# A change to a kernel

A Trainium2 kernel in raw Bass. Each change is traced through the code before it is run; then its result is given, and at the end why.

## The inputs

The reference program's inputs, by name, type and shape:

~~~text
L0_attn_x: float32 [4, 512, 256]
L0_attn_Wx: float32 [512, 256]
L0_attn_Wz: float32 [512, 256]
L0_attn_WB: float32 [8192, 256]
L0_attn_WC: float32 [8192, 256]
L0_attn_Wdt: float32 [64, 256]
L0_attn_Wlam: float32 [64, 256]
L0_attn_Wth: float32 [4096, 256]
L0_attn_A_log: float32 [64]
L0_attn_Bn_w: float32 [128]
L0_attn_Cn_w: float32 [128]
L0_attn_B_bias: float32 [64, 128]
L0_attn_C_bias: float32 [64, 128]
L0_attn_Wout: float32 [256, 512]
L0_ffn_Wr: float32 [64, 256]
L0_ffn_Wg: float32 [64, 256, 96]
L0_ffn_Wu: float32 [64, 256, 96]
L0_ffn_Wd: float32 [64, 96, 256]
~~~

## The kernel

This version passes the check below. Parts that the changes do not touch are left out, as marked.

~~~python
from contextlib import ExitStack, nullcontext
import numpy as np
import concourse.bass as bass
from concourse import mybir
F32 = mybir.dt.float32
F32R = mybir.dt.float32r
I32, U32 = mybir.dt.int32, mybir.dt.uint32
ALU = mybir.AluOpType
ACT = mybir.ActivationFunctionType
AX_X = mybir.AxisListType.X
P = 128
BATCH, SEQ, D = 4, 512, 256
SG = 2
KD = D // P
NE, NI, TOPK = 64, 96, 8
TT = SEQ // P
# ... lines 17 to 25 left out
NH, HP, NS = 64, 8, 128
NP = NH // 2
CL = 64
NC = SEQ // CL
DIN = NH * HP
KI = DIN // P
UN = 4
PW = 2 * HP
ROWW = 2 * SEQ + 32 * NC
BCW, THW = 4 * KD * P, KD * P
# ... lines 36 to 38 left out
TWO_PI = 6.283185
class Signal:
    def __init__(self, every, ctx, nc, name, ahead=0, unit=1):
        self.sem, self.first, self.unit = ctx.enter_context(nc.semaphore(name)), 1 + ahead, unit
        every.append(self)
    def at(self, n):
        return n * self.unit + self.first
def split_matmul(e, dst, pairs, start, stop):
    n, c, ins = len(pairs) * 3, 0, None
    for (ah, al), (mh, ml) in pairs:
        for a, m in ((ah, mh), (al, mh), (ah, ml)):
            ins = e.matmul(dst, a, m, start=start and c == 0, stop=stop and c == n - 1,
                           skip_group_check=not (start and stop))
            c += 1
    return ins
def build(nc, x_in, w_gu, w_down, w_router, w_att, w_x, w_z, w_dtl, w_dth, a_log, w_out, bias_in, norm_w_in,
          rank_in, ident_in, cst_in, out):
    with ExitStack() as ctx:
        signals = []
        def ev(name, ahead=0):
            return Signal(signals, ctx, nc, name, ahead)
        def arr(name):
            return Signal(signals, ctx, nc, name, unit=16)
        def soft(name):
# ... lines 63 to 69 stand in the diff
        xh, xl = sb("xh", [P, KD, SEQ], F32R), sb("xl", [P, KD, SEQ], F32R)
        xc, sq = sb("xc", [P, KD, SEQ]), sb("sq", [P, KD, SEQ])
        std, rstd = sb("std", [P, TT]), sb("rstd", [P, TT])
        eps_ln, eps_nm, magic, half_pi = (sb(n, [P, 1]) for n in ("eps_ln", "eps_nm", "magic", "half_pi"))
        mean_w = sb("mean_w", [P, P])
        ident = sb("ident", [P, P])
# ... lines 76 to 78 left out
        for n, w in (("shift_mask", SEQ), ("diag_mask", CL), ("last_row", 1), ("head_mask", 4),
# ... lines 80 to 85 left out
        before, every = sb("before", [P, P], F32R), sb("every", [P, P], F32R)
# ... lines 87 to 127 left out
        xd, yd = (nc.dram_tensor(n, [SLOTS, D], F32, kind="Internal").ap() for n in ("xd", "yd"))
        watt_dram = nc.dram_tensor("watt_dram", [NP, P, 2, ATW], F32R, kind="Internal").ap().bitcast(F32)
        attn_ctx = ctx
        sb = sb_in(attn_ctx)
# ... lines 132 to 138 stand in the diff
        x1 = sb("x1", [P, NH, TT, HP])
        rho = sb("rho", [P, NH, TT])
        x1p = [sb(f"x1p{i}", [P, P]) for i in range(4)]
        xwp = [sb(f"xwp{i}", [P, P]) for i in range(2)]
        st_in = bank[7][:, 256:512]
        st = sb("st", [P, 32 * NC])
        ysb = sb("ysb", [P, TT, DIN])
        decay_t = sb("decay_t", [P, NC, NP, 2])
        dt_bc, al_bc = ([sb(f"{n}{i}", [P, SEQ]) for i in range(2)] for n in ("dt_bc", "al_bc"))
        end_bc = [sb(f"end_bc{i}", [P, 32 * NC]) for i in range(4)]
        rr_bc = [sb(f"rr_bc{i}", [P, 4, SEQ]) for i in range(2)]
        wb, th = ([sb(f"{n}{i}", [P, 2, w], F32R) for i in range(2)] for n, w in (("wb", BCW), ("th", THW)))
# ... lines 151 to 154 left out
        wz_sb = xbc[0][:, 0:KD, :]
        wo_sb = xbc[0][:, KD:, :].rearrange("p a b -> p (a b)").rearrange("p (f m) -> p f m", f=KI)
        wdtl_sb = xbc[2][:, 0, 0:KD * 2 * NH].rearrange("p (k n) -> p k n", k=KD)
        wdth_sb = xbc[2][:, 1, 0:KD * NH].rearrange("p (k n) -> p k n", k=KD)
        neg_a = sb("neg_a", [NH, 1])
        bias = sb("bias", [P, NP, 4])
        norm_w = sb("norm_w", [P, 4])
        stdr = decay_t[0:36, :, :, :].rearrange("p k q a -> p (k q a)")
        rc_in, rc = sb("rc_in", [P, 32]), sb("rc", [P, 32])
        dks = [xc[:, i, :] for i in range(2)]
        m1, own = sq[:, 0, :], sq[:, 1, :]
# ... lines 166 to 172 stand in the diff
        alpha0 = rot[0][0:NH, 2, :]
        dect = rot[0][0:NH, 3, :]
        hrow = rot[1][0:NH, 0:3, :].rearrange("p a b -> p (a b)")[:, 0:ROWW]
        dtk = tmp[:, 0, :].rearrange("p (s t n) -> p s t n", s=2, t=TT)
# ... lines 177 to 181 left out
        silu_z = [sq4[:, f, :] for f in range(KI)]
        gated = rot[1]
        row_dram = nc.dram_tensor("row_dram", [NP, 2, ROWW], F32, kind="Internal").ap()
# ... lines 185 to 235 left out
        def layernorm_dve(e, r, streams, b=None):
# ... lines 237 to 245 left out
            for r, x, xc, sq, xn, h, l, std, rstd, mb, vb in runs:
                e.wait_ge(e_rb.sem, e_rb.at(r + 1))
                for k in range(KD):
                    e.tensor_tensor(xn[:, k, 0:SEQ], xc[:, k, :], mb[:, :], ALU.mult).then_inc(e_xn.sem, 1)
            for r, x, xc, sq, xn, h, l, std, rstd, mb, vb in runs if b is not None else ():
                for k in range(KD):
                    e.wait_ge(e_xh.sem, e_xh.at(KD * b + k + 1))
                    e.tensor_tensor(l[:, k, :], xn[:, k, 0:SEQ], h[:, k, :].bitcast(F32), ALU.subtract).then_inc(e_xl.sem, 1)
        def layernorm_act(e, r, streams, b=None):
            runs = [(r + i, x) + LN_TILES[i] for i, x in enumerate(streams)]
            for r, x, xc, sq, xn, h, l, std, rstd, mb, vb in runs:
                e.wait_ge(e_xc.sem, e_xc.at(r + 1))
                e.activation(sq[:, :, :], xc[:, :, :], ACT.Square).then_inc(e_sq.sem, 1)
            for r, x, xc, sq, xn, h, l, std, rstd, mb, vb in runs:
                e.wait_ge(e_var.sem, e_var.at(r + 1))
                e.activation(std[:, :], vb[:, 0:TT], ACT.Sqrt, bias=eps_ln[:, 0:1]).then_inc(e_std.sem, 1)
            for r, x, xc, sq, xn, h, l, std, rstd, mb, vb in runs if b is not None else ():
                for k in range(KD):
                    e.wait_ge(e_xn.sem, e_xn.at(KD * r + k + 1))
                    e.activation(h[:, k, :], xn[:, k, 0:SEQ], ACT.Copy).then_inc(e_xh.sem, 1)
# ... lines 266 to 272 left out
        def route_pe(e, g, h, r):
# ... lines 274 to 301 left out
            e.transpose(rowb, ecol[:, 0:1], ident[:, :]).then_inc(e_row.sem, 1)
        def route_act(e, g, h, r):
# ... lines 304 to 306 left out
            for p in range(4):
                e.wait_ge(e_xtT.sem, e_xtT.at(4 * g + p + 1))
                e.activation(xt[h][:, 2 * p:2 * p + 2, :].rearrange("p t d -> p (t d)"), xtb[p][:, :], ACT.Copy).then_inc(e_xt.sem, 1)
# ... lines 310 to 597 left out
        def blocks_sp(e, c):
# ... lines 599 to 616 left out
            def load_down(n, v):
                if B + n >= NWD:
                    e.wait_ge(e_dn.sem, e_dn.at(B + n - NWD + 1))
                e.dma_start(wd[n % NWD][:, :], w_down[v] if isinstance(v, int) else w_down[bass.ds(v, 1), :, :].rearrange("a i d -> (a i) d")).then_inc(a_wd[n % NWD].sem, 16)
# ... lines 621 to 692 left out
        gathers = lambda b: isinstance(b, int)
# ... lines 694 to 698 left out
        def gather_turn_pool(e, b, n, q, j):
# ... lines 700 to 702 left out
            e.indirect_dma_start(ykq[:, :], None, yd, bass.IndirectOffsetOnAxis(ic[j % 2][:, 0:1], 0)).then_inc(a_gk.sem, 16)
        def gather_turn_dve(e, b, n, q, it, j):
            tile = bass.ds(it >> 1, 1) if not isinstance(it, int) else slice(it >> 1, (it >> 1) + 1)
            w = w8[:, :, :].rearrange("p t k -> p (t k)")
            c = RT * TOPK + b * NP + q
            w = w[:, c:c + 1] if isinstance(c, int) else w[:, bass.ds(c, 1)]
            acc = acc4[:, tile, :].rearrange("p a d -> p (a d)")
            e.wait_ge(e_az.sem, e_az.at(b + 1))
            e.wait_ge(a_gk.sem, a_gk.at(n + 1))
            e.nop(nofuse=True)
            e.scalar_tensor_tensor(acc, ykq[:, :], w, acc, ALU.mult, ALU.add).then_inc(e_gc.sem, 1)
# ... lines 714 to 725 left out
        def stage_act(e, b, n, q, it, j):
# ... lines 727 to 729 left out
            e.activation(stage[j % 2][:, :], keep[:, bass.ds(tile, 1), :].rearrange("p a d -> p (a d)"), ACT.Copy).then_inc(e_xst.sem, 1)
        def scatter_turn_pool(e, b, n, q, it, j):
# ... lines 732 to 736 left out
            e.indirect_dma_start(xd[0:NRB * P, :], bass.IndirectOffsetOnAxis(ic[j % 2][:, 0:1], 0), stage[j % 2][:, :], None).then_inc(a_sp[j % 2].sem, 16)
# ... lines 738 to 755 left out
        e_th, e_tu, e_cum = ev("e_th", 1), ev("e_tu"), ev("e_cum")
        e_rnd, e_nfr, e_afr, e_cs = ev("e_rnd"), ev("e_nfr"), ev("e_afr"), ev("e_cs")
        e_xb, e_xcc = ev("e_xb"), ev("e_xcc", 2)
        e_t, e_R, e_D, e_xw, e_xp = ev("e_t", 6), ev("e_R"), ev("e_D"), ev("e_xw"), ev("e_xp")
        e_G, e_M, e_bte, e_bt = ev("e_G"), ev("e_M", 1), ev("e_bte"), ev("e_bt", 4)
        e_S, e_sm, e_H, e_Y, e_yev = ev("e_S", 1), ev("e_sm"), ev("e_H", 2), ev("e_Y", 3), ev("e_yev")
        e_pj, e_X, e_ssm, e_sr = ev("e_pj", 4), ev("e_X", 2), ev("e_ssm", 1), ev("e_sr")
        e_rl, e_p1, e_p2, e_p3, e_p4, e_p5, e_pc = (ev(n) for n in "e_rl e_p1 e_p2 e_p3 e_p4 e_p5 e_pc".split())
        e_z, e_sz, e_yT, e_gt, e_o = (ev(n) for n in "e_z e_sz e_yT e_gt e_o".split())
        W = [bank[4], bank[5], bank[6], bank[7]]
        XBANK = [bank[0], bank[1]]
# ... lines 767 to 773 stand in the diff
                for k in range(KD):
                    ins = e.matmul(xbanks[t][:, :], xn[:, k, t * P:(t + 1) * P], wx_sb[:, k, :], start=k == 0, stop=k == KD - 1)
                ins.then_inc(e_p2.sem, 1)
            e.wait_ge(a_aw.sem, a_aw.at(6 * (b + 1)))
            for k in range(KD):
                ins = e.matmul(W[0][0:NH, :], wdth_sb[:, k, :], xn[:, k, 0:SEQ], start=k == 0, stop=k == KD - 1)
# ... lines 780 to 786 left out
            first = None if is_first(b) else (b - 1) * (NP // 2) + 1
# ... lines 788 to 808 left out
        def prep_act(e, b):
# ... lines 810 to 813 left out
            parts = ((sp_e[0:NH, 0, :], W[0][0:NH, :]), (tok(sp_e, 1), steps_of(0)), (tok(sp_e, 2), steps_of(1)))
# ... lines 815 to 823 left out
            e.activation(tm(sp_e), tm(sp_e), ACT.Exp, scale=-1.0).then_inc(e_pc.sem, 1)
# ... lines 825 to 827 left out
            e.activation(neg_a[:, :], neg_a[:, :], ACT.Copy, scale=-1.0).then_inc(e_pc.sem, 1)
# ... lines 829 to 834 left out
            e.activation(alpha, dth, ACT.Exp, scale=neg_a[:, 0:1]).then_inc(e_pc.sem, 1)
# ... lines 836 to 840 left out
            e.activation(decay_t[CL:P, :, :, :], src, ACT.Copy).then_inc(e_p3.sem, 1)
# ... lines 842 to 850 left out
        def prep_dve(e, b):
# ... lines 852 to 873 left out
            e.scalar_tensor_tensor(dth, W[0][0:NH, :], 0.0, sp_l[0:NH, 0, :], ALU.max, ALU.add).then_inc(e_p6.sem, 1)
# ... lines 875 to 887 left out
            e.tensor_copy(end_rows[:, :, 1:NC], ends.unsqueeze(1).to_broadcast([NH, 32, NC - 1])).then_inc(e_p4.sem, 1)
# ... lines 889 to 896 left out
            wide = lambda a, t: a[:, t, :].unsqueeze(2).to_broadcast([P, NH, HP])
            for t in range(TT):
                if t == 2 and is_first(b):
                    wb_low_dve(e, 2, 0)
                if t == 2:
                    R_dve(e, b * (NP // 2))
                e.wait_ge(e_p2.sem, e_p2.at(TT * b + t + 1))
                src = xbanks[t][:, :].rearrange("p (n d) -> p n d", n=NH)
                ins = e.tensor_tensor(x1[:, :, t, :], src, wide(coef, t), ALU.mult)
# ... lines 906 to 912 stand in the diff
                e.wait_ge(e_wbs.sem, e_wbs.at(q))
                e.nop(nofuse=True)
                e.dma_start(wb_raw[:, :], pair_of(w_att, q)[:, 0:BCW]).then_inc(a_wbr.sem, 16)
            else:
                e.dma_start(wb[j % 2][:, :, :].bitcast(F32), pair_of(watt_dram, q)[:, :, 0:BCW]).then_inc(a_wb[j % 2].sem, 16)
# ... lines 918 to 924 left out
        def wb_store_sp(e, q, j):
            e.wait_ge(e_wbs.sem, e_wbs.at(q + 1))
            e.nop(nofuse=True)
            e.dma_start(pair_of(watt_dram, q)[:, :, 0:BCW], wb[j % 2][:, :, :].bitcast(F32)).then_inc(a_wst[j % 2].sem, 16)
# ... lines 929 to 932 left out
        def wb_high_act(e, q, j, stored):
            e.wait_ge(a_wbr.sem, a_wbr.at(q + 1))
            e.nop(nofuse=True)
            if stored is not None:
                e.wait_ge(e_pj.sem, e_pj.at(4 * (q - 1)))
# ... lines 938 to 940 left out
            e.activation(wb[j % 2][:, 0, :], wb_raw[:, :], ACT.Copy).then_inc(e_wbh.sem, 1)
        def wb_low_dve(e, q, j):
            e.wait_ge(e_wbh.sem, e_wbh.at(q + 1))
            e.tensor_tensor(wb[j % 2][:, 1, :], wb_raw[:, :], wb[j % 2][:, 0, :].bitcast(F32), ALU.subtract).then_inc(e_wbs.sem, 1)
        def th_high_act(e, q, j, stored):
# ... lines 946 to 952 left out
            e.activation(th[j % 2][:, 0, :], th_raw[:, :], ACT.Copy).then_inc(e_thh.sem, 1)
# ... lines 954 to 956 left out
        def attn_load_sp(e, b):
            wb_load_sp(e, b, 0, 0)
            th_load_sp(e, b, 0, 0)
            for dst, src in ((wx_sb, w_x), (wdtl_sb, w_dtl), (wdth_sb, w_dth),
                             (bias, bias_in), (norm_w, norm_w_in), (neg_a, a_log)):
                e.dma_start(dst[:], src).then_inc(a_aw.sem, 16)
# ... lines 963 to 967 left out
        def early_sp(e, b):
# ... lines 969 to 974 left out
            else:
                for i in range(2):
                    e.wait_ge(e_pj.sem, e_pj.at(4 * (b * NP + 1 + i)))
                    e.nop(nofuse=True)
                    wb_load_sp(e, b, 2 + i, i)
        def prep_sp(e, b):
            e.wait_ge(e_p4.sem, e_p4.at(b + 1))
            e.nop(nofuse=True)
            for a in range(2):
# ... lines 984 to 986 left out
                for kp in range(2):
                    dst = row_dram[:, kp, SEQ + a * (SEQ // 2):SEQ + (a + 1) * (SEQ // 2)]
                    s4 = hrow[r, SEQ:2 * SEQ].rearrange("p (t k c) -> p t k c", t=TT, k=2)
                    e.dma_start(dst.rearrange("q (t c) -> q t c", t=TT), s4[:, :, kp, :]).then_inc(a_roww.sem, 16)
# ... lines 991 to 1001 left out
        def row_sp(e, dst, q, cols, sem):
            for a in range(2):
                src = row_dram[q] if isinstance(q, int) else row_dram[bass.ds(q, 1)].rearrange("a r w -> (a r) w")
                half = slice(CL * a, CL * a + CL)
                e.dma_start(dst[half, :], src[a:a + 1, cols].to_broadcast([CL, cols.stop - cols.start])).then_inc(sem, 16)
        def dt_sp(e, q, j):
            row_sp(e, dt_bc[j % 2], q, slice(0, SEQ), a_dt[j % 2].sem)
        def al_sp(e, q, j):
            row_sp(e, al_bc[j % 2], q, slice(SEQ, 2 * SEQ), a_al[j % 2].sem)
        def end_sp(e, q, j):
            row_sp(e, end_bc[j % 4], q, slice(2 * SEQ, ROWW), a_end[j % 4].sem)
        def T_pe(e, m, j, cnt):
            if cnt is None:
# ... lines 1015 to 1021 stand in the diff
            e.wait_ge(e_th.sem, e_th.at(m + 1))
            e.wait_ge(a_dt[j % 2].sem, a_dt[j % 2].at(2 * cnt))
            e.scalar_tensor_tensor(W[2][:, :], W[2][:, :], float(1 / (2 * np.pi)), dt_bc[j % 2][:, :], ALU.mult, ALU.mult).then_inc(e_tu.sem, 1)
            e.wait_ge(e_tu.sem, e_tu.at(m + 1))
            e.wait_ge(e_nfr.sem, e_nfr.at(m))
            e.tensor_tensor_scan(cum[:, :], ones, W[2][:, :], 0.0, ALU.mult, ALU.add).then_inc(e_cum.sem, 1)
        def T_dve2(e, m, j):
            e.wait_ge(e_rnd.sem, e_rnd.at(m + 1))
            e.wait_ge(e_cs.sem, e_cs.at(m))
            e.wait_ge(e_cum.sem, e_cum.at(m + 1))
            e.scalar_tensor_tensor(nfr[:, :], W[2][:, :], MAGIC, cum[:, :], ALU.subtract, ALU.subtract).then_inc(e_nfr.sem, 1)
        def T_act2(e, m, j):
            e.wait_ge(e_cum.sem, e_cum.at(m + 1))
            e.wait_ge(e_nfr.sem, e_nfr.at(m))
# ... lines 1036 to 1054 stand in the diff
                e.wait_ge(e_sr.sem, e_sr.at(m // 2 if isinstance(m, int) else m >> 1))
            e.wait_ge(e_X.sem, e_X.at(4 * (m + 1)))
            first = 6 - 2 * (j % 2)
            for eo in range(2):
                for ty in range(2):
# ... lines 1060 to 1077 stand in the diff
            e.activation(stdr, SSB[0:36, :], ACT.Sqrt, scale=1.0 / NS, bias=eps_nm[0:36, 0:1]).then_inc(e_sr.sem, 1)
        def R_dve(e, gm):
            e.wait_ge(a_r1.sem, a_r1.at(2 * (gm + 1)))
            e.wait_ge(a_r2.sem, a_r2.at(gm))
            e.reciprocal(rc[:, :], rc_in[:, :]).then_inc(e_rc.sem, 1)
        e_rc = ev("e_rc")
        def R_sp1(e, gm):
            e.wait_ge(e_sr.sem, e_sr.at(gm + 1))
            e.nop(nofuse=True)
            e.wait_ge(e_rc.sem, e_rc.at(gm))
            e.nop(nofuse=True)
            for ty in range(2):
                rows = stdr[32 * ty:32 * ty + 4, :].rearrange("r (c w) -> r c w", w=32)
                e.dma_start(rc_in[CL * ty:CL * ty + CL, :], rows).then_inc(a_r1.sem, 16)
        def R_sp2(e, gm, par):
            e.wait_ge(e_rc.sem, e_rc.at(gm + 1))
            e.nop(nofuse=True)
            e.dma_start(rr_dram[par].rearrange("r (c w) -> (r c) w", w=32), rc[:, :]).then_inc(a_r2.sem, 16)
        def R_sp3(e, gm, par):
            e.wait_ge(a_r2.sem, a_r2.at(gm + 1))
            e.nop(nofuse=True)
            e.wait_ge(e_xcc.sem, e_xcc.at(2 * (gm - 1)))
            e.nop(nofuse=True)
            for a in range(2):
                src = rr_dram[par].rearrange("(g a) t -> a g t", a=2)[a:a + 1]
                e.dma_start(rr_bc[par][CL * a:CL * a + CL, :, :], src.to_broadcast([CL, 4, SEQ])).then_inc(a_rr[par].sem, 16)
# ... lines 1104 to 1107 left out
        def F_dve1(e, n, j, cnt):
            e.wait_ge(e_X.sem, e_X.at(4 * (n + 1)))
            par = (j // 2) % 2
            if j % 2 == 0:
                e.wait_ge(a_rr[par].sem, a_rr[par].at(2 * cnt))
            for ty, dst in ((0, e_xb), (1, e_xcc)):
                r = rr_bc[par][:, 2 * ty + j % 2, :]
                both = xbc[j][:, 2 * ty:2 * ty + 2, :]
                e.tensor_tensor(both, both, r.unsqueeze(1).to_broadcast([P, 2, SEQ]), ALU.mult).then_inc(dst.sem, 1)
        def F_dve2(e, n, j, cnt):
            p2, dk = j % 2, dks[j % 2]
            e.wait_ge(a_al[j % 2].sem, a_al[j % 2].at(2 * cnt))
            e.wait_ge(e_M.sem, e_M.at(n - 1))
            e.tensor_tensor_scan(dk, constant("shift_mask"), al_bc[j % 2][:, :], 0.0, ALU.add, ALU.mult).then_inc(e_D.sem, 1)
            e.wait_ge(e_D.sem, e_D.at(n + 1))
            e.wait_ge(e_xp.sem, e_xp.at(n + 1))
            e.wait_ge(e_S.sem, e_S.at(n - 1))
            dend = dk.rearrange("p (c w) -> p c w", w=CL)[:, :, CL - 1:CL].to_broadcast([P, 2 * TT, PW])
            e.scalar_tensor_tensor(xwp[p2][:, :].rearrange("p (c w) -> p c w", w=PW), dend, constant("last_row"),
                                             x1p[j][:, :].rearrange("p (c w) -> p c w", w=PW), ALU.add, ALU.mult).then_inc(e_xw.sem, 1)
        def F_dve3(e, n, j, q, types):
            if types[0] == 0:
                e.wait_ge(e_xcc.sem, e_xcc.at(n + 1))
                e.wait_ge(e_cs.sem, e_cs.at(n + 1))
                e.wait_ge(e_Y.sem, e_Y.at(n - 1))
                e.wait_ge(e_R.sem, e_R.at(n))
            X, R = xbc[j], rot[j % 2]
            for ty in types:
# ... lines 1136 to 1142 stand in the diff
            for ty in types:
                e.wait_ge(e_t.sem, e_t.at(2 * n + ty + 1))
                e.tensor_tensor(R[:, 2 * ty, :], R[:, 2 * ty, :], tmp[:, 2 * ty + 1, :], ALU.subtract)
                ins = e.tensor_tensor(R[:, 2 * ty + 1, :], R[:, 2 * ty + 1, :], tmp[:, 2 * ty, :], ALU.add)
            if ty == 1:
                ins.then_inc(e_R.sem, 1)
        e_own, e_Dp = ev("e_own"), ev("e_Dp")
        def own_pool(e, n, q):
            blocks = lambda a: a.rearrange("p (c w) -> p c w", w=CL)
# ... lines 1152 to 1154 left out
            e.tensor_tensor(blocks(own), constant("diag_mask").unsqueeze(1).to_broadcast([P, 2 * TT, CL]), r.unsqueeze(2).to_broadcast([P, 2 * TT, CL]), ALU.mult).then_inc(e_own.sem, 1)
        def D_pool(e, n, j):
            e.wait_ge(e_own.sem, e_own.at(n + 1))
            e.wait_ge(e_xw.sem, e_xw.at(n + 1))
            e.tensor_tensor(dks[j % 2], dks[j % 2], own, ALU.add).then_inc(e_Dp.sem, 1)
        def XP_act(e, n, j, q):
            e.wait_ge(e_Y.sem, e_Y.at(n - 3))
            for dst, src in ((x1p, x1),):
                v = src[:, bass.ds(2 * q, 2) if not isinstance(q, int) else slice(2 * q, 2 * q + 2), :, :]
                for k in range(2):
                    o = dst[j % 4][:, :].rearrange("p (c k d) -> p c k d", c=2 * TT, k=2)[:, :, k, :]
# ... lines 1166 to 1204 stand in the diff
            e.wait_ge(e_xw.sem, e_xw.at(p + 1))
            e.wait_ge(e_M.sem, e_M.at(p + 1))
            xw = xwp[j % 2][:, :].rearrange("p (a t w) -> p a t w", a=2, t=TT)
            S = W[3]
            for eo in range(2):
                for t in range(TT):
                    nk = 2 if t < TT - 1 else 1
                    o = S[:, eo * 128:(eo + 1) * 128].rearrange("p (a d k) -> p a k d", a=2, d=HP)[:, :, 2 * t + 1:2 * t + 1 + nk, :]
                    i = xw[:, :, t, :].rearrange("p a (k d) -> p a k d", k=2)[:, :, 0:nk, :]
                    ins = e.matmul(o, btr[:, eo, t * P:(t + 1) * P], i, start=True, stop=True)
            ins.then_inc(e_S.sem, 1)
        def K_dve2(e, p, j, cnt):
            e.wait_ge(e_S.sem, e_S.at(p + 1))
            e.wait_ge(e_Y.sem, e_Y.at(p))
            v = lambda a: a.rearrange("p (c d k) -> p c d k", d=HP, k=NC)[:, :, :, 1:NC]
            e.tensor_tensor(v(st_in), v(W[3][:, 0:256]),
                                      constant("head_mask").unsqueeze(2).unsqueeze(3).to_broadcast([P, 4, HP, NC - 1]), ALU.mult).then_inc(e_sm.sem, 1)
            e.wait_ge(e_sm.sem, e_sm.at(p + 1))
# ... lines 1223 to 1256 stand in the diff
            T = not (last and j == UN - 1)
            A = not last or j == 0
            SS = not last or j <= 1
            RG = j % 2 == 1 and not (last and j == 3)
            K = not (first and j == 0)
            return T, A, SS, RG, K
        def turn_pe(e, b, it, first, last):
            N, Q, NB = b * NP + it * UN, it * UN, NP // UN
            for j in range(UN):
                n, q, p, jp = N + j, Q + j, N + j - 1, (j - 1) % UN
                T, A, SS, RG, K = in_turn(j, first, last)
                ac = None if is_first(b) else (b - 1) * (NP // 2) + it * 2 + (j + 3) // 2 + 1
                tc = None if is_first(b) else (b - 1) * (NP // 2) + it * 2 + (j + 1) // 2 + 1
# ... lines 1270 to 1291 stand in the diff
                if last and j >= 1:
                    unread(e, SSB[:, :], 18 if j == 1 else 2)
# ... lines 1294 to 1300 stand in the diff
                n, q, p, jp = N + j, Q + j, N + j - 1, (j - 1) % UN
                T, A, SS, RG, K = in_turn(j, first, last)
# ... lines 1303 to 1332 stand in the diff
                n, q, p, jp = N + j, Q + j, N + j - 1, (j - 1) % UN
                T, A, SS, RG, K = in_turn(j, first, last)
                gm = b * (NP // 2) + it * 2 + j // 2
                if gathers(b):
# ... lines 1337 to 1346 stand in the diff
            for j in range(UN):
                n, q, p, jp = N + j, Q + j, N + j - 1, (j - 1) % UN
                T, A, SS, RG, K = in_turn(j, first, last)
# ... lines 1350 to 1382 stand in the diff
                n, q, p, jp = N + j, Q + j, N + j - 1, (j - 1) % UN
                T, A, SS, RG, K = in_turn(j, first, last)
                gm = b * (NP // 2) + it * 2 + j // 2
                if is_first(b) and not (last and j >= 1):
                    wb_store_sp(e, q + 3, j + 1)
                if is_first(b) and not last:
                    wb_load_sp(e, b, q + 4, j)
                if is_first(b) and not (last and j >= 2):
# ... lines 1391 to 1402 left out
                if not last:
                    e.wait_ge(e_pj.sem, e_pj.at(4 * (n + 3)))
# ... lines 1405 to 1411 left out
                if RG:
                    R_sp(e, gm + 1, (j // 2 + 1) % 2)
        def pairs_pe(e, b):
            N, NB, G = b * NP, NP // UN, b * (NP // 2)
            e.wait_ge(e_x12.sem, e_x12.at(b + 1))
            e.wait_ge(e_z0.sem, e_z0.at(b + 1))
            turn_pe(e, b, 0, True, False)
            with e.Fori(1, NB - 1) as it:
# ... lines 1420 to 1428 stand in the diff
            Y_pe(e, p, j, 0)
        def pairs_act(e, b):
            N, NB, G = b * NP, NP // UN, b * (NP // 2)
            T_act2(e, N, 0)
            A_act(e, N + 2, 2, [0, 1])
            T_act3(e, N, 0)
# ... lines 1435 to 1437 left out
            A_act(e, N + 2, 2, [2, 3])
            e.wait_ge(e_x12.sem, e_x12.at(b + 1))
            XP_act(e, N, 0, 0)
            turn_act(e, b, 0, True, False)
            with e.Fori(1, NB - 1) as it:
# ... lines 1443 to 1450 stand in the diff
            if gathers(b):
                e.memset(acc4, 0.0).then_inc(e_az.sem, 1)
            e.wait_ge(e_x12.sem, e_x12.at(b + 1))
            e.nop(nofuse=True)
            own_pool(e, N, 0)
            turn_pool(e, b, 0, True, False)
            with e.Fori(1, NB - 1) as it:
                turn_pool(e, b, it, False, False)
            turn_pool(e, b, NB - 1, False, True)
        def pairs_dve(e, b):
            N, NB, G = b * NP, NP // UN, b * (NP // 2)
            T_dve1(e, N, 0, G + 1)
            T_dve2(e, N, 0)
# ... lines 1464 to 1468 left out
            with e.Fori(1, NB - 1) as it:
                turn_dve(e, b, it, False, False)
            turn_dve(e, b, NB - 1, False, True)
# ... lines 1472 to 1478 stand in the diff
            e.nop(nofuse=True)
            th_load_sp(e, b, 2, 0)
            turn_sp(e, b, 0, True, False)
            with e.Fori(1, NB - 1) as it:
                turn_sp(e, b, it, False, False)
            turn_sp(e, b, NB - 1, False, True)
            e.wait_ge(e_t.sem, e_t.at(2 * (N + NP - 3)))
            e.nop(nofuse=True)
            e.dma_start(wz_sb, w_z).then_inc(a_tw.sem, 16)
            e.dma_start(wo_sb, w_out).then_inc(a_tw.sem, 16)
            if is_first(b):
                for i in range(2):
                    e.wait_ge(a_wst[i].sem, a_wst[i].at(NP // 2))
# ... lines 1492 to 1510 stand in the diff
                ins.then_inc(e_yT.sem, 1)
            if gathers(b):
                tokens_pe(e, b)
            unread(e, bank[5][:, :], 5)
            e.wait_ge(e_gt.sem, e_gt.at(KI * (b + 1)))
            for m in range(KD):
                for f in range(KI):
                    ins = e.matmul(bank[4 + m][:, :], wo_sb[:, f, m * P:(m + 1) * P], gated[:, f, :], start=f == 0, stop=f == KI - 1)
                ins.then_inc(e_o.sem, 1)
        def tail_dve(e, b, s):
            e.wait_ge(e_Y.sem, e_Y.at((b + 1) * NP))
            for f in range(KI):
                e.wait_ge(e_sz.sem, e_sz.at(KI * b + f + 1))
                e.wait_ge(e_yT.sem, e_yT.at(KI * b + f + 1))
                e.tensor_tensor(gated[:, f, :], silu_z[f], bank[f][:, :], ALU.mult).then_inc(e_gt.sem, 1)
# ... lines 1526 to 1535 left out
        def start_signals(e, n):
            for v in signals[n::5]:
                if v.first:
                    e.sem_inc(v.sem, v.first)
# ... lines 1540 to 1563 left out
        def _(e):
# ... lines 1565 to 1568 left out
            e.activation(col[:, :], rank_raw[:, 2 * P:], ACT.Copy).then_inc(e_init.sem, 1)
# ... lines 1570 to 1624 left out
        def _(e):
# ... lines 1626 to 1628 left out
            e.dma_start(ident[:, :], ident_in).then_inc(a_const.sem, 16)
# ... lines 1630 to 1654 left out
def arrays_of(a):
# ... lines 1656 to 1665 left out
    bias = np.concatenate([per_row(a["L0_attn_B_bias"]), per_row(a["L0_attn_C_bias"])], axis=2)
# ... lines 1667 to 1671 left out
    last = (p % CL == CL - 1).astype(np.float32)[:, None]
# ... lines 1673 to 1707 left out
~~~

## The check

Each version is built for the chip and then run in the instruction-level simulator with its race detector on. The run must end, and the outputs must be finite and agree with the reference within bounds. A version can fail by a data race, a semaphore race, a deadlock, NaN or inf, wrong values, a read of memory that it has not written, or a refusal by the build. The simulator fills memory that was never written with NaN and refuses most reads of bytes that still belong to an earlier tile. The race detector takes semaphore waits and drains, with what follows from them, as order. Queue order serves between TensorE's matmuls and transposes, except in the row-tile case below; on another engine it does not order a compute instruction's write after an earlier compute instruction's read, whatever the distance. It also counts as data races, when nothing orders them, two engines on one PSUM bank and 32-partition quadrant, reads included; two matmuls from different row tiles of one tiling mode into one bank and quadrant; and two Pool instructions in which different Q7 cores both read or both write the same 16 partitions, the cores being counted from each operand's start partition. A wait on an engine's compute instruction covers its earlier compute instructions. Most reads of SBUF or PSUM bytes last written under another tensor's name are refused, padding included.

## Change 1, to the kernel above

~~~diff
--- before.py
+++ after.py
@@ -63,7 +63,10 @@
             return Signal(signals, ctx, nc, name, ahead=-1, unit=16)
         def sb_in(c):
             return lambda name, shape, dt=F32: c.enter_context(nc.sbuf_tensor(name, shape, dt))
-        bank = [ctx.enter_context(nc.psum_tensor(f"bank{i}", [P, SEQ], F32)) for i in range(8)]
+        psum = lambda name, shape: ctx.enter_context(nc.psum_tensor(name, shape, F32))
+        bank = [psum(f"bank{i}", [P, SEQ])[:, :] for i in range(4)]
+        cs_sn = psum("cs_sn", [P, 2, SEQ])
+        bank += [cs_sn[:, i, :] for i in range(2)] + [psum(f"bank{i}", [P, SEQ])[:, :] for i in (6, 7)]
         sb = sb_in(ctx)
         xs = sb("xs", [P, BATCH, KD, SEQ])
         xn = sb("xn", [P, KD, SEQ + 2])
@@ -132,7 +135,6 @@
         xbc = [sb(f"xbc{i}", [P, 4, SEQ]) for i in range(4)]
         rot = [sb(f"rot{i}", [P, 4, SEQ]) for i in range(2)]
         tmp = sb("tmp", [P, 4, SEQ])
-        cs_sn = [sb(f"cs_sn{i}", [P, 2, SEQ]) for i in range(2)]
         ths, nfr = (sb(n, [P, SEQ]) for n in ("ths", "nfr"))
         sq4 = sb("sq4", [P, 4, SEQ])
         btr = sb("btr", [P, 2, SEQ])
@@ -166,7 +168,7 @@
         cinv = sq[:, 0, 0:TT * NH].rearrange("p (t n) -> p t n", t=TT)
         one, cum = sb("one", [P, 1]), sb("cum", [P, SEQ])
         ones = one[:, :].to_broadcast([P, SEQ])
-        ytmp = cum[0:CL, :]
+        ytmp = cum[0:CL, 0:SEQ // 2]
         afr = ths
         dth = rot[0][0:NH, 0, :]
         alpha = rot[0][0:NH, 1, :]
@@ -767,7 +769,8 @@
         SSB, YB = bank[2], bank[3]
         pair_w = lambda w, i, k: [w[:, hl, (i * KD + k) * P:(i * KD + k + 1) * P] for hl in range(2)]
         xpair = [(xh[:, k, :], xl[:, k, :]) for k in range(KD)]
-        y4 = lambda a: a.rearrange("p (k h d) -> p k h d", k=NC, h=2 * UN)
+        y4 = lambda a: a.rearrange("p (k h d) -> p k h d", k=NC, h=4)
+        Y_of = YB[:, 0:SEQ // 2]
         xbanks = [bank[3], W[3], W[0], W[1]]
         def prep_pe(e, b, r):
             def inner(t):
@@ -906,7 +909,7 @@
             ins.then_inc(e_x12.sem, 1)
             e.wait_ge(e_x12.sem, e_x12.at(b + 1))
             e.memset(st_in, 0.0)
-            e.memset(YB[CL:P, 0:CL], 0.0).then_inc(e_z0.sem, 1)
+            e.memset(YB[CL:P, 0:2 * PW], 0.0).then_inc(e_z0.sem, 1)
         e_x12, e_z0 = ev("e_x12"), ev("e_z0")
         def wb_load_sp(e, b, q, j):
             if is_first(b):
@@ -1015,7 +1018,6 @@
                 e.wait_ge(e_ths.sem, e_ths.at(m + 1))
             else:
                 e.wait_ge(a_th[j % 2].sem, a_th[j % 2].at(cnt))
-            e.wait_ge(e_bt.sem, e_bt.at(2 * (m - 2)))
             e.wait_ge(e_nfr.sem, e_nfr.at(m))
             split_matmul(e, W[2][:, :], [(pair_w(th[j % 2], 0, k), xpair[k]) for k in range(KD)], True, True).then_inc(e_th.sem, 1)
         def T_dve1(e, m, j, cnt):
@@ -1036,19 +1038,26 @@
             e.activation(W[2][:, :], cum[:, :], ACT.Identity, bias=magic[:, 0:1]).then_inc(e_rnd.sem, 1)
         def T_act3(e, m, j):
             e.wait_ge(e_nfr.sem, e_nfr.at(m + 1))
-            e.wait_ge(e_t.sem, e_t.at(2 * (m - 1)))
             e.activation(afr[:, :], nfr[:, :], ACT.Abs).then_inc(e_afr.sem, 1)
-            e.activation(cs_sn[j % 2][:, 1, :], nfr[:, :], ACT.Sin, scale=-TWO_PI)
+            e.wait_ge(e_t.sem, e_t.at(2 * m))
+            e.activation(cs_sn[:, 1, :], nfr[:, :], ACT.Sin, scale=-TWO_PI)
             e.wait_ge(e_afr.sem, e_afr.at(m + 1))
-            e.activation(cs_sn[j % 2][:, 0, :], afr[:, :], ACT.Sin, scale=-TWO_PI, bias=half_pi[:, 0:1]).then_inc(e_cs.sem, 1)
-        def A_pe(e, m, j, cnt, parts=range(4)):
+            e.activation(cs_sn[:, 0, :], afr[:, :], ACT.Sin, scale=-TWO_PI, bias=half_pi[:, 0:1]).then_inc(e_cs.sem, 1)
+        by_turns = lambda i: XBANK[i % 2]
+        beside_transposes = lambda i: XBANK[0 if i == 2 else 1]
+        def A_pe(e, m, j, cnt, parts=range(4), of=by_turns):
             if parts[0] == 0 and cnt is None:
                 e.wait_ge(e_wbs.sem, e_wbs.at(m + 1))
             elif parts[0] == 0:
                 e.wait_ge(a_wb[j % 2].sem, a_wb[j % 2].at(cnt))
             for i in parts:
-                e.wait_ge(e_X.sem, e_X.at(4 * m + i - 1))
-                split_matmul(e, XBANK[i % 2][:, :], [(pair_w(wb[j % 2], i, k), xpair[k]) for k in range(KD)],
+                if of is by_turns:
+                    e.wait_ge(e_X.sem, e_X.at(4 * m + i - 1))
+                elif i == 2:
+                    e.wait_ge(e_bt.sem, e_bt.at(2 * (m - 3)))
+                else:
+                    e.wait_ge(e_X.sem, e_X.at(4 * m + (0, 1, 0, 2)[i]))
+                split_matmul(e, of(i)[:, :], [(pair_w(wb[j % 2], i, k), xpair[k]) for k in range(KD)],
                              True, True).then_inc(e_pj.sem, 1)
         def ss_pe(e, m, j):
             if j % 2 == 0:
@@ -1060,18 +1069,14 @@
                     ins = e.matmul(SSB[32 * ty:32 * ty + 32, :], one_hot[:, first:first + 32], sq4[:, 2 * ty + eo, :],
                                    start=j % 2 == 0 and eo == 0, stop=j % 2 == 1 and eo == 1, skip_group_check=True)
             ins.then_inc(e_ssm.sem, 1)
-        def A_act(e, m, j, parts=range(4)):
+        def A_act(e, m, j, parts=range(4), of=by_turns):
             if parts[0] == 0:
                 e.wait_ge(e_t.sem, e_t.at(2 * (m - 3)))
             for i in parts:
-                A_copy_act(e, m, j, i)
-                A_square_act(e, m, i)
-        def A_copy_act(e, m, j, i):
-            e.wait_ge(e_pj.sem, e_pj.at(4 * m + i + 1))
-            e.activation(xbc[j % 4][:, i, :], XBANK[i % 2][:, :], ACT.Copy, scale=norm_w[:, i:i + 1])
-        def A_square_act(e, m, i):
-            e.wait_ge(e_ssm.sem, e_ssm.at(m))
-            e.activation(sq4[:, i, :], XBANK[i % 2][:, :], ACT.Square).then_inc(e_X.sem, 1)
+                e.wait_ge(e_pj.sem, e_pj.at(4 * m + i + 1))
+                e.activation(xbc[j % 4][:, i, :], of(i)[:, :], ACT.Copy, scale=norm_w[:, i:i + 1])
+                e.wait_ge(e_ssm.sem, e_ssm.at(m))
+                e.activation(sq4[:, i, :], of(i)[:, :], ACT.Square).then_inc(e_X.sem, 1)
         def R_act(e, gm):
             e.wait_ge(e_ssm.sem, e_ssm.at(2 * (gm + 1)))
             e.wait_ge(a_r1.sem, a_r1.at(2 * gm))
@@ -1136,7 +1141,7 @@
                 bias_of = lambda i: bias[:, bass.ds(q, 1) if not isinstance(q, int) else slice(q, q + 1), i:i + 1].rearrange("p a c -> p (a c)")
                 for o, i in ((R, 2 * ty), (tmp, 2 * ty + 1)):
                     ins = e.scalar_tensor_tensor(o[:, 2 * ty:2 * ty + 2, :], X[:, i, :].unsqueeze(1).to_broadcast([P, 2, SEQ]),
-                                                 bias_of(i), cs_sn[j % 2][:, :, :], ALU.add, ALU.mult)
+                                                 bias_of(i), cs_sn[:, :, :], ALU.add, ALU.mult)
                 ins.then_inc(e_t.sem, 1)
         def F_pool(e, n, j, types):
             R = rot[j % 2]
@@ -1166,39 +1171,43 @@
                     in_chunk = constant("chunk_mask")[:, k:k + 1]
                     ins = e.activation(o, v.rearrange("p a t d -> p (a t) d"), ACT.Copy, scale=in_chunk)
             ins.then_inc(e_xp.sem, 1)
-        def K1_pe(e, p, j, with_F, with_T):
+        G_of = [W[3][:, 0:SEQ // 2], YB[:, SEQ // 2:]]
+        def G_pe(e, p, j):
             R = rot[j % 2]
             e.wait_ge(e_R.sem, e_R.at(p + 1))
             e.wait_ge(e_H.sem, e_H.at(p))
-            e.nop(nofuse=True)
-            for a in range(2):
-                dst, h = W[3 if a == 0 else 0], slice(CL * a, CL * a + CL)
-                for k in range(NC):
-                    o = dst[CL * (k % 2):CL * (k % 2) + CL, CL * (k // 2):CL * (k // 2) + CL]
-                    for eo in range(2):
-                        ins = e.matmul(o, R[h, eo, CL * k:CL * k + CL], R[h, 2 + eo, CL * k:CL * k + CL],
-                                       start=eo == 0, stop=eo == 1)
+            e.wait_ge(e_M.sem, e_M.at(p))
+            e.nop(nofuse=True)
+            for t in range(TT):
+                for eo in range(2):
+                    for a in range(2):
+                        h = slice(CL * a, CL * a + CL)
+                        for k in (2 * t, 2 * t + 1):
+                            o = G_of[a][CL * (k % 2):CL * (k % 2) + CL, CL * t:CL * t + CL]
+                            ins = e.matmul(o, R[h, eo, CL * k:CL * k + CL], R[h, 2 + eo, CL * k:CL * k + CL],
+                                           start=eo == 0, stop=eo == 1)
             ins.then_inc(e_G.sem, 1)
-            for eo in range(2):
-                if eo == 1:
-                    e.wait_ge(e_nfr.sem, e_nfr.at(p + 1 + with_F + with_T))
-                    e.nop(nofuse=True)
-                for t in range(TT):
-                    ins = e.transpose(W[1 + eo][:, t * P:(t + 1) * P], R[:, eo, t * P:(t + 1) * P], ident[:, :])
-                ins.then_inc(e_bte.sem, 1)
-        def K_act(e, p, j):
-            for eo in range(2):
-                e.wait_ge(e_bte.sem, e_bte.at(2 * p + eo + 1))
-                e.wait_ge(e_S.sem, e_S.at(p))
-                e.activation(btr[:, eo, :], W[1 + eo][:, :], ACT.Copy).then_inc(e_bt.sem, 1)
+        def tr_pe(e, p, j, eo, drained=None):
+            if eo == 0:
+                e.wait_ge(e_R.sem, e_R.at(p + 1))
+            if drained is not None:
+                e.wait_ge(e_X.sem, e_X.at(drained))
+            e.wait_ge(e_bt.sem, e_bt.at(2 * p + eo))
+            for t in range(TT):
+                ins = e.transpose(XBANK[0][:, t * P:(t + 1) * P], rot[j % 2][:, eo, t * P:(t + 1) * P], ident[:, :])
+            ins.then_inc(e_bte.sem, 1)
+        def K_act(e, p, j, eo):
+            e.wait_ge(e_bte.sem, e_bte.at(2 * p + eo + 1))
+            e.wait_ge(e_S.sem, e_S.at(p))
+            e.activation(btr[:, eo, :], XBANK[0][:, :], ACT.Copy).then_inc(e_bt.sem, 1)
         def K_dve1(e, p, j):
             e.wait_ge(e_G.sem, e_G.at(p + 1))
             e.wait_ge(e_Dp.sem, e_Dp.at(p + 1))
             e.wait_ge(e_Y.sem, e_Y.at(p))
-            half, dk = slice(0, SEQ // 2), dks[j % 2]
+            dk = dks[j % 2]
             for a in range(2):
-                g, c = W[3 if a == 0 else 0][:, half], slice(a * SEQ // 2, (a + 1) * SEQ // 2)
-                ins = e.tensor_tensor(m1[:, c], g, dk[:, c], ALU.mult)
+                c = slice(a * SEQ // 2, (a + 1) * SEQ // 2)
+                ins = e.tensor_tensor(m1[:, c], G_of[a], dk[:, c], ALU.mult)
             ins.then_inc(e_M.sem, 1)
         def K2_pe(e, p, j):
             e.wait_ge(e_bt.sem, e_bt.at(2 * (p + 1)))
@@ -1223,34 +1232,33 @@
             e.wait_ge(a_end[j % 4].sem, a_end[j % 4].at(2 * cnt))
             e.tensor_tensor_scan(st[:, :], end_bc[j % 4][:, :], st_in, 0.0, ALU.mult, ALU.add).then_inc(e_H.sem, 1)
         def Y_pe(e, p, j, yev):
-            R, y, hist = rot[j % 2], YB[:, :].rearrange("p (k w) -> p k w", k=NC), st[:, :].rearrange("p (o w k) -> p o w k", o=2, k=NC)
+            R, y, hist = rot[j % 2], Y_of.rearrange("p (k w) -> p k w", k=NC), st[:, :].rearrange("p (o w k) -> p o w k", o=2, k=NC)
             c4 = lambda a: a.rearrange("p (c k d) -> p c k d", k=2, d=HP)
-            c16 = slice(PW * j, PW * j + PW)
-            if j == 0:
+            w = PW * (j % 2)
+            if j % 2 == 0:
                 e.wait_ge(e_yev.sem, e_yev.at(yev))
             e.wait_ge(e_H.sem, e_H.at(p + 1))
             for i in range(2 * (NC - 1)):
                 k, eo = 1 + i // 2, i % 2
                 if i < 2 * TT:
                     a, t = i // TT, i % TT
-                    o = y[0:CL, 2 * t:2 * t + 2, PW * j + HP * a:PW * j + HP * a + HP]
+                    o = y[0:CL, 2 * t:2 * t + 2, w + HP * a:w + HP * a + HP]
                     e.matmul(o, m1[:, (a * TT + t) * CL:(a * TT + t + 1) * CL], c4(x1p[j][:, :])[:, a * TT + t],
                              start=True, stop=True)
-                ins = e.matmul(y[CL:P, k, c16], R[:, 2 + eo, CL * k:CL * k + CL], hist[:, eo, :, k], start=eo == 0, stop=eo == 1)
+                ins = e.matmul(y[CL:P, k, w:w + PW], R[:, 2 + eo, CL * k:CL * k + CL], hist[:, eo, :, k], start=eo == 0, stop=eo == 1)
             ins.then_inc(e_Y.sem, 1)
-        def Y_dve(e, p, q4, n, nfr_done):
+        def Y_dve(e, p, q2, n):
             e.wait_ge(e_Y.sem, e_Y.at(p + 1))
-            if isinstance(q4, int):
-                dec, cols = decay_t[CL:P, :, q4:q4 + UN, :], slice(q4 * PW, (q4 + UN) * PW)
+            if isinstance(q2, int):
+                dec, cols = decay_t[CL:P, :, q2:q2 + 2, :], slice(q2 * PW, (q2 + 2) * PW)
             else:
-                dec, cols = decay_t[CL:P, :, bass.ds(q4, UN), :], bass.ds(q4 * PW, UN * PW)
-            dec = dec.rearrange("p k q a -> p k (q a)").unsqueeze(3).to_broadcast([CL, NC, 2 * UN, HP])
-            e.wait_ge(e_nfr.sem, e_nfr.at(nfr_done))
-            e.tensor_tensor(y4(ytmp), y4(YB[CL:P, :]), dec, ALU.mult).then_inc(e_ym.sem, 1)
+                dec, cols = decay_t[CL:P, :, bass.ds(q2, 2), :], bass.ds(q2 * PW, 2 * PW)
+            dec = dec.rearrange("p k q a -> p k (q a)").unsqueeze(3).to_broadcast([CL, NC, 4, HP])
+            e.tensor_tensor(y4(ytmp), y4(Y_of[CL:P, :]), dec, ALU.mult).then_inc(e_ym.sem, 1)
             e.wait_ge(e_ym.sem, e_ym.at(n + 1))
             for h in range(2):
                 of = lambda a: a.rearrange("p (t h w) -> p t h w", t=TT, h=2)[:, :, h, :]
-                ins = e.tensor_tensor(ysb[h * CL:(h + 1) * CL, :, cols], of(ytmp), of(YB[0:CL, :]), ALU.add)
+                ins = e.tensor_tensor(ysb[h * CL:(h + 1) * CL, :, cols], of(ytmp), of(Y_of[0:CL, :]), ALU.add)
             ins.then_inc(e_yev.sem, 1)
         e_ym = ev("e_ym")
         def in_turn(j, first, last):
@@ -1270,22 +1278,25 @@
                 Y = not (first and j < 2)
                 if T:
                     T_pe(e, n + 1, j + 1, tc)
-                if A:
-                    A_pe(e, n + 3, j + 3, ac, [0])
                 if SS:
                     ss_pe(e, n + 2, j)
+                if A:
+                    A_pe(e, n + 3, j + 3, ac, [0], beside_transposes)
                 if Y:
-                    Y_pe(e, n - 2, (j - 2) % UN, b * NB + it)
+                    Y_pe(e, n - 2, (j - 2) % UN, b * (NP // 2) + it * 2 + (j - 2) // 2)
+                if K:
+                    tr_pe(e, p, jp, 0, None if A else 4 * (b + 1) * NP)
                 if A:
-                    A_pe(e, n + 3, j + 3, ac, [1])
+                    A_pe(e, n + 3, j + 3, ac, [1], beside_transposes)
                 if last and j == 2:
                     unread(e, SSB[:, :], 8)
                 if last and j >= 2:
                     z_pe(e, b, j - 2)
                 if K:
-                    K1_pe(e, p, jp, True, T)
+                    tr_pe(e, p, jp, 1)
+                    G_pe(e, p, jp)
                 if A:
-                    A_pe(e, n + 3, j + 3, ac, [2])
+                    A_pe(e, n + 3, j + 3, ac, [2], beside_transposes)
                 if last and j == 1:
                     e.wait_ge(e_sr.sem, e_sr.at((b + 1) * (NP // 2)))
                     e.nop(nofuse=True)
@@ -1294,7 +1305,7 @@
                 if K:
                     K2_pe(e, p, jp)
                 if A:
-                    A_pe(e, n + 3, j + 3, ac, [3])
+                    A_pe(e, n + 3, j + 3, ac, [3], beside_transposes)
         def turn_act(e, b, it, first, last):
             N, Q, NB = b * NP + it * UN, it * UN, NP // UN
             for j in range(UN):
@@ -1303,30 +1314,30 @@
                 gm = b * (NP // 2) + it * 2 + j // 2
                 if not gathers(b):
                     stage_act(e, b, n, q, it, j)
+                if not (first and j == 0):
+                    T_act3(e, n, j)
+                if RG:
+                    R_act(e, gm + 1)
+                if T:
+                    T_act2(e, n + 1, j + 1)
                 if A:
-                    e.wait_ge(e_t.sem, e_t.at(2 * n))
-                    A_copy_act(e, n + 3, j + 3, 0)
+                    A_act(e, n + 3, j + 3, [0], beside_transposes)
+                if K:
+                    K_act(e, p, jp, 0)
                 if T:
                     XP_act(e, n + 1, j + 1, q + 1)
-                    T_act2(e, n + 1, j + 1)
-                if A:
-                    A_square_act(e, n + 3, 0)
                 if is_first(b) and not last:
                     wb_high_act(e, q + 4, j, it * 2 + j // 2 + 2)
                 if is_first(b) and not (last and j >= 1):
                     th_high_act(e, q + 3, j + 1, it * 2 + (j + 1) // 2 + 1)
-                if RG:
-                    R_act(e, gm + 1)
                 if A:
-                    A_act(e, n + 3, j + 3, [1])
-                if K:
-                    K_act(e, p, jp)
-                if T:
-                    T_act3(e, n + 1, j + 1)
+                    A_act(e, n + 3, j + 3, [1], beside_transposes)
                 if last and j >= 2:
                     z_act(e, b, j - 2)
+                if K:
+                    K_act(e, p, jp, 1)
                 if A:
-                    A_act(e, n + 3, j + 3, [2, 3])
+                    A_act(e, n + 3, j + 3, [2, 3], beside_transposes)
         def turn_pool(e, b, it, first, last):
             N, Q, NB = b * NP + it * UN, it * UN, NP // UN
             for j in range(UN):
@@ -1337,10 +1348,10 @@
                     gather_turn_pool(e, b, n, q, j)
                 else:
                     scatter_turn_pool(e, b, n, q, it, j)
+                F_pool(e, n, j, [0])
                 D_pool(e, n, j)
                 if T:
                     own_pool(e, n + 1, q + 1)
-                F_pool(e, n, j, [0])
                 F_pool(e, n, j, [1])
         def turn_dve(e, b, it, first, last):
             N, Q, NB = b * NP + it * UN, it * UN, NP // UN
@@ -1350,33 +1361,26 @@
                 gm = b * (NP // 2) + it * 2 + j // 2
                 if T:
                     T_dve1(e, n + 1, j + 1, b * (NP // 2) + it * 2 + (j + 1) // 2 + 1)
+                F_dve2(e, n, j, b * (NP // 2) + it * 2 + j // 2 + 1)
                 F_dve1(e, n, j, b * NB + it + 1)
-                F_dve2(e, n, j, b * (NP // 2) + it * 2 + j // 2 + 1)
+                if RG:
+                    R_dve(e, gm + 1)
+                F_dve3(e, n, j, q, [0])
                 if T:
                     T_dve2(e, n + 1, j + 1)
-                if j == 1 and not first:
-                    Y_dve(e, n - 2, q - 1 - UN, b * NB + it - 1, n + 1 + T)
                 if is_first(b) and not last:
                     wb_low_dve(e, q + 4, j)
                 if is_first(b) and not (last and j >= 1):
                     th_low_dve(e, q + 3, j + 1)
-                early = last and j >= 1
-                if early:
-                    F_dve3(e, n, j, q, [0])
+                if gathers(b):
+                    gather_turn_dve(e, b, n, q, it, j)
                 if K:
                     K_dve1(e, p, jp)
-                if RG:
-                    R_dve(e, gm + 1)
-                if gathers(b):
-                    gather_turn_dve(e, b, n, q, it, j)
-                if not early:
-                    F_dve3(e, n, j, q, [0])
+                if j % 2 == 1 and not (first and j == 1):
+                    Y_dve(e, n - 2, q - 3, b * (NP // 2) + it * 2 + (j - 3) // 2)
+                F_dve3(e, n, j, q, [1])
                 if K:
-                    if last and j >= 2:
-                        F_dve3(e, n, j, q, [1])
                     K_dve2(e, p, jp, b * NB + it + (j > 0))
-                if not (last and j >= 2):
-                    F_dve3(e, n, j, q, [1])
         def turn_sp(e, b, it, first, last):
             N, Q, NB = b * NP + it * UN, it * UN, NP // UN
             for j in range(UN):
@@ -1420,9 +1424,11 @@
                 turn_pe(e, b, it, False, False)
             turn_pe(e, b, NB - 1, False, True)
             p, j = N + NP - 1, UN - 1
+            Y_pe(e, p - 1, j - 1, (b + 1) * (NP // 2) - 1)
+            tr_pe(e, p, j, 0)
             z_pe(e, b, 2)
-            Y_pe(e, p - 1, j - 1, 0)
-            K1_pe(e, p, j, False, False)
+            tr_pe(e, p, j, 1)
+            G_pe(e, p, j)
             unread(e, SSB[:, :], 2)
             K2_pe(e, p, j)
             z_pe(e, b, 3)
@@ -1443,8 +1449,9 @@
                 turn_act(e, b, it, False, False)
             turn_act(e, b, NB - 1, False, True)
             p, j = N + NP - 1, UN - 1
-            K_act(e, p, j)
+            K_act(e, p, j, 0)
             z_act(e, b, 2)
+            K_act(e, p, j, 1)
             z_act(e, b, 3)
         def pairs_pool(e, b):
             N, NB, G = b * NP, NP // UN, b * (NP // 2)
@@ -1472,7 +1479,7 @@
             p, j = N + NP - 1, UN - 1
             K_dve1(e, p, j)
             K_dve2(e, p, j, (b + 1) * NB)
-            Y_dve(e, p, NP - UN, b * NB + NB - 1, N + NP)
+            Y_dve(e, p, NP - 2, (b + 1) * (NP // 2) - 1)
         def pairs_sp(e, b):
             N, NB, G = b * NP, NP // UN, b * (NP // 2)
             e.wait_ge(e_th.sem, e_th.at(N + 1))
@@ -1492,19 +1499,21 @@
                     e.wait_ge(a_tst[i].sem, a_tst[i].at(NP // 2))
         def z_pe(e, b, f):
             e.wait_ge(a_tw.sem, a_tw.at(2 * (b + 1)))
-            if f >= 2:
-                e.wait_ge(e_sz.sem, e_sz.at(KI * b + f - 1))
+            if f == 0:
+                e.wait_ge(e_X.sem, e_X.at(4 * (b + 1) * NP))
+            else:
+                e.wait_ge(e_sz.sem, e_sz.at(KI * b + f))
             for k in range(KD):
-                ins = e.matmul(XBANK[f % 2][:, :], wz_sb[:, k, f * P:(f + 1) * P], xn[:, k, 0:SEQ], start=k == 0, stop=k == KD - 1)
+                ins = e.matmul(XBANK[1][:, :], wz_sb[:, k, f * P:(f + 1) * P], xn[:, k, 0:SEQ], start=k == 0, stop=k == KD - 1)
             ins.then_inc(e_z.sem, 1)
         def z_act(e, b, f):
             e.wait_ge(e_ssm.sem, e_ssm.at((b + 1) * NP))
             e.wait_ge(e_z.sem, e_z.at(KI * b + f + 1))
-            e.activation(silu_z[f], XBANK[f % 2][:, :], ACT.Silu).then_inc(e_sz.sem, 1)
+            e.activation(silu_z[f], XBANK[1][:, :], ACT.Silu).then_inc(e_sz.sem, 1)
         def tail_pe(e, b):
             e.wait_ge(e_sz.sem, e_sz.at(KI * (b + 1)))
             unread(e, SSB[:, :], 6)
-            e.wait_ge(e_yev.sem, e_yev.at((b + 1) * (NP // UN)))
+            e.wait_ge(e_yev.sem, e_yev.at((b + 1) * (NP // 2)))
             for f in range(KI):
                 for t in range(TT):
                     ins = e.transpose(bank[f][:, t * P:(t + 1) * P], ysb[:, t, f * P:(f + 1) * P], ident[:, :])
~~~

### Trace

1. Hunks in order.
- `bank[4]`, `bank[5]` become the halves of a PSUM tensor `cs_sn`. The SBUF pair `cs_sn0/1` goes.
- `ytmp` shrinks to `cum[0:CL, 0:256]`.
- `y4` takes h=4, and `Y_of = YB[:, 0:256]`. The memset is of `YB[CL:P, 0:32]`.
- `T_pe` loses its `e_bt` wait. `T_act3` moves its `e_t` wait to `2*m`.
- `A_pe`/`A_act` gain `beside_transposes` (banks 0/1).
- `K1_pe` splits into `tr_pe` (bank 0) and `G_pe` (banks 7 and 3). `K_act` goes one `eo` at a time.
- `Y_pe` and `Y_dve` work per two pairs. `Y_dve` loses its `e_nfr` wait.
- Turn orders on PE, ACT, Pool and DVE are rewritten. Epilogues, `z_pe`/`z_act` on bank 1 and the `tail_pe` count follow.

2. PSUM space and legality. Four banks, one double tensor and banks 6 and 7 make 8 banks, 16 KiB per partition. `F_dve3` reads X from SBUF and `cs_sn` from PSUM, one PSUM input. `K_dve1` reads `G_of[a]` from PSUM and `dk` from SBUF, also one. The printed Pool code reads `R` and `tmp`, both SBUF. All legal.

3. Does `T_act3(0)` write banks 4 and 5 while `prep_dve` still reads `xbanks[2]`, `xbanks[3]` there? It waits `e_nfr.at(N+1)`, given by `T_dve2(N)`. In the printed bodies, `prep_dve`'s reads of `xbanks` end with the `e_x12` increment and `pairs_dve` starts with `T_dve1`; with prep issued first, the wait covers them. For later m, `e_t.at(2*m)` means both `F_dve3(m-1)` parts have read the old `cs_sn`. For m=5 it asks 10 increments, exactly pairs 0 to 4. In the turn this runs before `F_dve3(n,[0])`, so there is no circle.

4. `afr` lost the earlier wait: may Abs for m overwrite `ths` while Sin for m-1 reads it? Abs waits `e_nfr.at(m+1)`. `T_dve2(m)` waits `e_cs.at(m)`, raised by that Sin. Closed by that chain.

5. Bank 0 and bank 1, turn n=5, m=8. Part 0 (bank 1) waits `e_X.at(32)`, all of pair 7 drained. That also frees bank 0 for `tr_pe(4,0)`. Part 1 (bank 1) waits 33. `tr_pe(4,1)` waits `e_bt.at(9)`, the copy of eo=0. Part 2 (bank 0) waits `e_bt.at(10)`, both copies. Part 3 (bank 1) waits 34, part 1's square. ACT's order is part 0, K0, part 1, K1, parts 2 and 3, matching PE's. Without A, `drained` is `4*(b+1)*NP`, the final count. No conflict.

6. Bank 7. `G_pe(p)` waits `e_H.at(p)`, so `st_in` of the previous pair has been scanned. `K2_pe` waits `e_M.at(p+1)` before overwriting `W[3][:, 0:256]`. `K_dve2` writes `st_in` after `e_S.at(p+1)`, and the next PE write to the bank waits `e_H`. Row tiles: the printed `G_pe` has a=0 in bank 7 and a=1 in bank 3, so the two row tiles use different banks.

7. Bank 3. Does `Y_pe` collide with a DVE read of `G_of[1]`? `Y_pe(p)` waits `e_H.at(p+1)`, raised after `K_dve1(p)` on DVE. Does `G_pe` collide with `Y_dve`? In an odd turn, `Y_dve` comes after `K_dve1(n-1)`, which needed `e_G.at(n)`. PE's next bank 3 write is even-slot `Y_pe(n-1)` with a `yev` wait. Counts: turn j=2, it=0 needs 0. Turn j=0, it=1 needs 1, supplied by j=3, it=0. Turn j=2, it=1 needs 2, supplied by j=1, it=1. The last `Y_pe(30)` needs 15, and the final `Y_dve` gives 16. These agree, and columns q-3 and q-2 are the right pairs.

8. Deadlock on the new order, middle turn. `T_dve1(n+1)` needs `T_pe(n+1)`. `T_act2(n+1)` needs `e_cum`. `T_dve2(n+1)` needs `e_rnd`, and also `e_cs.at(n+1)` from `T_act3(n)` at the turn's head. `R_act` needs `e_ssm` from `ss_pe(n+2)`, now ahead of `A_pe` and dependent only on the previous turn's `e_X`. `R_dve(gm+1)` needs SP's copy after `e_sr`. Some SP waits before it are left out. The printed ones (`e_wbs`, `e_pj.at(4*(n+3))`) were met the turn before. No circle is visible.

9. `ytmp` aliases `cum`. `T_dve2(m)` reads it: `scalar_tensor_tensor(nfr, W[2], MAGIC, cum, ...)`, completion `e_nfr`. `Y_dve` writes it: `tensor_tensor(y4(ytmp), ...)`. The removed line `e.wait_ge(e_nfr.sem, e_nfr.at(nfr_done))` stood directly before that write, with `nfr_done = n+1+T`. Does another wait replace it?
 Take turn j=3, it=0, n=3, T true. DVE issues `T_dve1(4)`, `F_dve2(3)`, `F_dve1(3)`, `R_dve`, `F_dve3(3,[0])`, `T_dve2(4)` (raises `e_nfr` to pair 4's count), the low copies, possibly a gather, `K_dve1(2)`, then `Y_dve(1)`.
 DVE's waits after `T_dve2(4)` and before the `ytmp` write, by producer:
 - `e_G.at(3)`: `G_pe(2)`. PE before it had `T_pe(4)` waiting `e_nfr.at(4)`, pairs 0 to 3 only, then `e_X`, `e_H.at(2)`, `e_M.at(2)`, `e_R.at(3)`, `e_bt.at(5)`.
 - that `e_bt` comes from ACT's `K_act(2,0)`, behind `T_act3(3)` (`e_nfr.at(4)`) and `T_act2(4)` (`e_cum.at(5)`, `e_nfr.at(4)`). Neither holds pair 4's `e_nfr`.
 - `e_Dp.at(3)`: the previous turn's `D_pool(2)`.
 - `e_Y.at(2)` in both blocks: `Y_pe(1)`, dependent on the previous turn's `e_H`.
 - `e_wbh`, `e_thh`, and the gather's `e_az` and `a_gk`: requests based on printed ACT and Pool work that does not wait for pair 4's `e_nfr`. Their inner lines are partly left out.

10. Could a self-wait on a later DVE increment cover it? `e_tu` does so for `T_dve1` against the previous `Y_dve`, and `e_D` comes earlier in the turn. Between `T_dve2(4)` and the `ytmp` write, increments `e_wbs`, `e_ths`, `e_gc` and `e_M` are raised, but no DVE wait asks for those new values: `A_pe(6)` asks `e_wbs.at(7)`, one turn older, and `K2_pe(2)` asks `e_M.at(3)` but nothing from it returns before `Y_dve`. `e_ym` is waited after the write. The old PE wait `e_nfr.at(p+1+with_F+with_T)` in `K1_pe`, which would have ordered this through `e_G`, was removed too.
 So a read of `cum[0:64, 0:256]` and a later write there rest on DVE queue order alone. The check does not accept that for a write after a read.

11. Weighing. Banks, counts and transposes close. The open place is the `ytmp` write over `cum` after `T_dve2(n+1)`, met first at j=3 of turn 0 and repeated on every odd turn with T. It holds on every schedule, since no printed chain carries that `e_nfr` value. The values would probably be right, so the race detector should speak first. The forecast is a data race; the residual doubt lies in unprinted waits.

Verdict before the run: it fails with a data race (chance of passing: 20 in 100).

### Result

The version failed with a data race.

~~~text
RaceCondition: Single-core race (core 0)
WRITE(cum) without proper synchronization with prior op READ(cum) which is DVE instruction #780, but this WRITE is only synchronized with DVE instructions through #776.
Prior Instruction I-25702 : DVE TensorScalarPtr wait:S[e_cum]>=6 out=[dt.float32@nfr_set:[[512, 128], [1, 512]]] in=[dt.float32@bank6_set:[[512, 128], [1, 512]], 12582912, dt.float32@cum_set:[[512, 128], [1, 512]]] op0=AluOpType.subtract reverse0=False op1=AluOpType.subtract reverse1=False apply_transpose=False is_tensor_scalar_addr=False is_scalar_tensor_tensor=True is_tensor_tensor_scan=False negate_second_output=False  update:S[e_nfr]++1
Current Instruction I-25717 : DVE TensorTensor wait:S[e_Y]>=6 out=[dt.float32@cum_set:[[512, 64], [1, 256]]] in=[dt.float32@bank3_set+32768:[[512, 64], [1, 256]], dt.float32@decay_t_set+32768:[[512, 64], [64, 8], [1, 4], [0, 8]]] op=AluOpType.mult  update:S[e_ym]++1
~~~

## Trying a fix

Steps 9 and 10 found this fault. `e_cum` at 6 is `T_dve2(4)`, instruction #780, and `e_Y` at 6 is `Y_dve(1)`, synchronized only through #776. The `ytmp` write needs the dropped `e_nfr` wait; placing it at the odd-turn call also covers the epilogue's `Y_dve`.

~~~diff
--- before.py
+++ after.py
@@ -1378,4 +1378,5 @@
                     K_dve1(e, p, jp)
                 if j % 2 == 1 and not (first and j == 1):
+                    e.wait_ge(e_nfr.sem, e_nfr.at(n + 1 + T))
                     Y_dve(e, n - 2, q - 3, b * (NP // 2) + it * 2 + (j - 3) // 2)
                 F_dve3(e, n, j, q, [1])
~~~

With T the wait asks for `T_dve2(n+1)`, otherwise for `T_dve2(n)`; at n=3 its value is 6. That increment is already issued on DVE, so no circle arises, and no further `cum` read follows before the epilogue. The next `T_dve1` is ordered through `e_tu`. The printed bank and count chains close, so the remaining risk is a second race or deadlock hidden in left-out lines. Chance of passing: 82 in 100.

The patched version passed the check.

The run confirms that the wait removes the reported race and that no other fault shows; the patched version was not run on a chip. The patch cures the fault and takes back only the removal of that wait; the rest of the change stays.

The forecast's "no further `cum` read follows before the epilogue" is false: the add in `Y_dve` reads `ytmp`. The `e_sm` wait of `K_dve2` on DVE's own later instruction, after that add in the same turn, orders that read before the final write.

## Why change 1 failed

The deciding rule is the check's: outside TensorE, queue order does not order a compute instruction's write after an earlier compute instruction's read; a wait or an explicit drain must. Before the change, the `e_nfr` wait directly before the `ytmp` write in `Y_dve` protected these lines.

On a chip, likely only the checker objects. The Trainium skill's PSUM and TensorE pages call DVE strict FIFO, and further DVE instructions stand between. The hazard measured on its VectorE page is a read after a write; it does not measure this case. Not run.

The trace in hindsight. Step 9 decided it, and its pairs match the message.

Step 8's "dependent only on the previous turn's `e_X`" names the waits inside `ss_pe` on odd turns, where `R_act` runs. It does not hold for even turns, where `ss_pe` also waits `e_sr.at(m // 2 ...)`, raised by `R_act`.

Step 10 is false in "which would have ordered this through `e_G`": in `K1_pe` the `e_G` increment came before the `e_nfr` wait at `eo == 1`, so that wait did not order `K_dve1`; it reached DVE only later, for instance through `e_bte`, `e_bt` and `e_S`. The wait in `Y_dve` was the protection.

Steps 8 and 9 leaned partly on left-out SP, ACT and Pool lines. The patched version's pass settles for the simulator the doubts over banks, counts and deadlock in steps 3 to 8.

To carry over. When a wait is removed from a routine whose scratch aliases another buffer, find the earlier reads of that buffer, also those on the writer's own queue when the engine is not TensorE. Check that some wait or explicit drain before the write still covers each read, directly or through a chain of waits. For a compute instruction's read, the increment waited for may be the read's own or that of a later compute instruction on the reader's engine.
